# A change to a kernel

A Trainium2 kernel in raw Bass for eight cores. Each change is traced through the code before it is run; then its result is given, and at the end why.

## The inputs

The reference program's inputs, by name, type and shape, before any split over the cores:

~~~text
x: float32 [2, 512, 128]
cond_1024: float32 [2, 128]
L0_cond_w_q: float32 [128, 128]
L0_cond_b_q: float32 [128]
L0_cond_w_k: float32 [128, 128]
L0_cond_b_k: float32 [128]
L0_cond_w_v: float32 [128, 128]
L0_cond_b_v: float32 [128]
L0_cond_w_o: float32 [128, 128]
L0_cond_b_o: float32 [128]
L0_cond_w_f1: float32 [128, 512]
L0_cond_b_f1: float32 [512]
L0_cond_w_f2: float32 [512, 128]
L0_cond_b_f2: float32 [128]
L0_cond_w_ada: float32 [128, 768]
L0_cond_b_ada: float32 [768]
L0_ffn_wqkv: float32 [2, 128, 1536]
L0_ffn_q_scale: float32 [2, 64]
L0_ffn_k_scale: float32 [2, 64]
L0_ffn_wo: float32 [2, 512, 128]
L0_ffn_ln_g: float32 [2, 128]
L0_ffn_ln_b: float32 [2, 128]
L0_ffn_w1: float32 [2, 128, 682]
L0_ffn_b1: float32 [2, 682]
L0_ffn_w2: float32 [2, 341, 128]
L0_ffn_b2: float32 [2, 128]
~~~

## The kernel

This version passes the check below. Parts that the changes do not touch are left out, as marked.

~~~python
import math
from contextlib import ExitStack
import concourse.bass as bass
from concourse import mybir
F32 = mybir.dt.float32
F16 = mybir.dt.float16
BF16 = mybir.dt.bfloat16
I32 = mybir.dt.int32
ALU = mybir.AluOpType
ACT = mybir.ActivationFunctionType
AXX = mybir.AxisListType.X
P = 128
CORES_PER_BATCH = 4
WARM = 14
WIN = 64
QK_SCALE = 8.0
HALO = 2 * (WIN + 2)
EPS = 1e-7
# ... lines 19 to 24 stand in the diff
SMALL_NORM = 1 / 32
SMALL_RATIO = math.atanh(SMALL_NORM) / SMALL_NORM
HEADS, LOCAL_DIM, LOCAL_HEADS, DIM, FF, DEPTH = 16, 64, 8, 128, 512, 2
INNER = LOCAL_DIM * LOCAL_HEADS
HID = int(DIM * 4 * 2 / 3)
HID_CHUNKS = [(c, min(P, HID - c)) for c in range(0, HID, P)]
NH = len(HID_CHUNKS)
GROUPS = HEADS // 4
FF_CHUNKS = FF // P
LOCAL_TILES = 2
WINDOWS = LOCAL_TILES * 2 - 1
QUERIES = WINDOWS * WIN
FEW = 32
FF_WIDE = 2 * DIM + 1
PACKS = {
    "ada": (("cond", 1), ("b_ada", 6), ("w_ada", 6 * DIM)),
    "eye": (("eye", P),),
# ... lines 42 to 49 stand in the diff
    T = S // P
    TQ = LOCAL_TILES
    SQ = TQ * P
    H, HD, G = HEADS, D // HEADS, GROUPS
# ... lines 54 to 59 stand in the diff
    KEYS = [slice(0, SQ), slice(WIN, SQ)]
    ASKS = [slice(WIN, SQ), slice(P - FEW, SQ)]
    FFN = [slice(WIN, P), slice(P - FEW, P)]
    ASKED = [slice(0, QN), slice(WIN - FEW, QN)]
    LATE = slice(WIN - FEW, WIN)
# ... lines 65 to 69 left out
    with ExitStack() as ctx:
        def sb(name, shape, dt=F32):
            return ctx.enter_context(nc.sbuf_tensor(name, shape, dt))
        bank = ctx.enter_context(nc.psum_tensor("bank", [P, 8, 512], F32))
        def bk(i, n=512, at=0):
            return bank[:, i, at:at + n]
        parts = {}
# ... lines 77 to 89 left out
        w_o, b_o = parts["w_o"], parts["b_o"]
        b_f2 = parts["b_f2"]
# ... lines 92 to 105 stand in the diff
        b1 = [parts["b1", l].rearrange("p (k c) -> p k c", k=2) for l in range(DEPTH)]
        ln = [parts["ln", l] for l in range(DEPTH)]
        b2 = [parts["b2", l] for l in range(DEPTH)]
        eye_h = sb("eye_h", [P, P], F16)
        eye_b = sb("eye_b", [P, P], BF16)
        mask_b = sb("mask_b", [P, NW, P], BF16)
# ... lines 112 to 117 stand in the diff
            n = math.prod(sizes.values()) // (4 // mybir.dt.size(dt))
            a = room[:, at[0]:at[0] + n]
            at[0] += n
            return (a if dt == F32 else a.bitcast(dt)).rearrange(f"p ({pattern}) -> p {pattern}", **sizes)
        in_attention, in_layers = [0], [0]
# ... lines 123 to 131 left out
        root = sb("root", [P, 3, n_heads + n_all])
# ... lines 133 to 159 left out
        fixed = sb("fixed", [P, D + 1])
# ... lines 161 to 178 stand in the diff
        few_probs_T = sb("few_probs_T", [P, 2, P])
        p_loc = sb("p_loc", [P, NW, PAIRS, P])
# ... lines 181 to 184 left out
        gate_T = sb("gate_T", [P, NH, SQ])
        names = """warm_s x_in_0 x_in_1 x_in_2 x_in_3 ada_in eye_in pre_in post_in local_in layer_in_0 layer_in_1 out_s eyes zero_s
# ... lines 187 to 193 stand in the diff
        QKV = (2, 3, 4, 5)
        IDLE = 5
        KT, QT = (0, 2, 4, 5), (6, 7)
# ... lines 197 to 216 stand in the diff
        def twice(a):
            return a.rearrange("p t h d -> p (t h) d").unsqueeze(2).to_broadcast([P, a.shape[1] * H, 2, HD])
# ... lines 219 to 237 left out
        def _(pool):
# ... lines 239 to 273 left out
            for t in range(T):
                pool_v.tensor_tensor(v_aug[:, t, :, 0:HD], u_kv[:, t, 1, :, :],
                                     kv_f[:, t, 1, :].unsqueeze(2).to_broadcast([P, H, HD]), ALU.mult).then_inc(q["v_s"], 1)
            pool.wait_ge(q["high_s"], 3)
            ks = four(k_split[:, T // 2:])
            pool_v.tensor_tensor(ks[:, :, 1:4:2, :], twice(k_f[:, T // 2:]), ks[:, :, 0:3:2, :], ALU.subtract).then_inc(q["late_split_s"], 1)
# ... lines 280 to 288 stand in the diff
            few_roots(sml[:, 4, 0:TQ], sml[:, 1, 0:TQ], 0.5)
# ... lines 290 to 293 left out
                few_roots(sml[:, 7, 0:TQ], sml[:, 6, 0:TQ], -0.5)
# ... lines 295 to 310 stand in the diff
                    pool_v.tensor_tensor(sml[:, 5, t:t + 1], sml[:, 1, t:t + 1], powers[-0.5], ALU.pow).then_inc(q["lstd_s"], 1)
        @block.tensor
        def _(pe):
            mm, tr = nc.tensor.matmul, nc.tensor.transpose
# ... lines 315 to 317 left out
            pe.wait_ge(q["warm_s"], 1)
# ... lines 319 to 445 left out
            def tokens_T(l, t):
                pe.wait_ge(q["x_s"], l * TQ + t + 1)
                x_l = x_layer[:, l]
                at = KEYS[l].start if t == 0 else 0
                mm(bk(L_HS[t], P - at, at)[0:64], x_l[:, t, 0:64], eye_f[:, at:P], start=True, stop=True, skip_group_check=True)
                last = mm(bk(L_HS[t], P - at, at)[64:P], x_l[:, t, 64:D], shift[:, t, at:P], start=True, stop=(t == 0), skip_group_check=True)
# ... lines 452 to 543 stand in the diff
                        to = 2 * (j % 2) + j // 2
# ... lines 545 to 548 left out
            def few_out(l):
                pe.wait_ge(q["lo_s"], l * NW + 1)
                for a in range(2):
                    last = mm(bk(W_OT[0], WIN, a * WIN), o_loc[WIN:P, 0, 2 * a:2 * a + 2, :].rearrange("p r d -> p (r d)"),
# ... lines 553 to 558 stand in the diff
                last.then_inc(q["lpT_mm"], 1)
            def window_values(l, j):
# ... lines 561 to 567 stand in the diff
                    pe.wait_ge(q["lpT_act"], l + 1)
# ... lines 569 to 603 left out
            def down(l, t):
                cols = FFN[l] if t == 0 else slice(0, P)
                for c, (c0, cn) in enumerate(HC):
                    pe.wait_ge(q["lff_s"], (l * TQ + t) * NH + c + 1)
# ... lines 608 to 610 left out
            pe.wait_ge(q["local_in"], 16)
# ... lines 612 to 638 stand in the diff
                    window_values(l, 0)
# ... lines 640 to 667 left out
        def _(act):
# ... lines 669 to 732 left out
            ac(hT[:, 0:P], bk(H2T[0], P), ACT.Copy).then_inc(q["h2T_act"], 1)
            act.wait_ge(q["a_s"], TQ)
            for t in range(TQ):
# ... lines 736 to 765 stand in the diff
                ac(pT_loc[:, j, :, :].rearrange("p r c -> p (r c)"), bk(W_PT[j]), ACT.Copy).then_inc(q["lpT_act"], 1)
            def few_out_T(l):
                act.wait_ge(q["loT_mm"], l * NW + 1)
                ac(oT_loc[:, 0, :, :, P - FEW:P], bk(W_OT[0], 4 * FEW).rearrange("p (a r c) -> p r a c", r=2, a=2), ACT.Copy).then_inc(q["loT_s"], 1)
            def window_out_T(l, j):
                act.wait_ge(q["loT_mm"], l * NW + j + 1)
# ... lines 772 to 774 left out
            def norm_T(l, t):
                act.wait_ge(q["lhT_mm"], l * TQ + t + 1)
                ac(hT[:, FFN[l]], bk(F_HT[t], P)[:, FFN[l]], ACT.Identity, scale=ln[l][:, 0:1], bias=ln[l][:, 1:2]).then_inc(q["lhT_act"], 1)
            def gate(l, t):
                act.wait_ge(q["lg_mm"], l * TQ + t + 1)
                cols = FFN[l] if t == 0 else slice(0, P)
                for c, (c0, cn) in enumerate(HC):
                    ac(gate_T[0:cn, c, t * P + cols.start:t * P + cols.stop], bank[0:cn, F_GATE[t], c * P + cols.start:c * P + cols.stop], ACT.Gelu,
                       bias=b1[l][0:cn, 1, c:c + 1]).then_inc(q["lgate_s"], 1)
            act.wait_ge(q["zero_s"], 5)
# ... lines 785 to 798 stand in the diff
                    few_exp(l)
# ... lines 800 to 813 left out
        def _(dve):
# ... lines 815 to 822 left out
            def link(ins):
                after(mark(ins))
            def tt(o, a, b, op):
                link(v.tensor_tensor(o, a, b, op))
            def ts(o, a, s1, op0, s2=None, op1=ALU.bypass):
                link(v.tensor_scalar(o, a, s1, s2, op0, op1))
            def stt(o, a, sc, b, op0, op1):
                link(v.scalar_tensor_tensor(o, a, sc, b, op0, op1))
# ... lines 831 to 876 left out
            def inverse_std(n, step, moments_at, meanwhile=None):
# ... lines 878 to 902 left out
                roots_in()
# ... lines 904 to 909 stand in the diff
                tt(ada_col[:, :], bk(ADA, 2), parts["b_ada"][:, 0:2], ALU.add)
                v.tensor_scalar(ada_col[:, 1:2], ada_col[:, 1:2], 1.0, None, ALU.add).then_inc(q["ada_s"], 1)
            inverse_std(T, 1, moments_at)
            for t in range(T):
                v.tensor_scalar(xn[:, t, :], x_in[:, t, :], mean_var[:, t, 0:1], sml[:, 4, t:t + 1], ALU.subtract, ALU.mult).then_inc(q["xn_s"], 1)
# ... lines 915 to 1087 left out
            def done(t, ins):
# ... lines 1089 to 1159 stand in the diff
            def few_normalise(l):
                dve.wait_ge(q["lpv_mm"], l * NW + 1)
# ... lines 1162 to 1165 left out
            def window_probs_T(l, j):
                dve.wait_ge(q["lpT_mm"], l * NW + j + 1)
# ... lines 1168 to 1201 left out
            def gated(l, t):
                dve.wait_ge(q["la_mm"], l * TQ + t + 1)
                cols = FFN[l] if t == 0 else slice(0, P)
                for c, (c0, cn) in enumerate(HC):
                    dve.wait_ge(q["lgate_s"], (l * TQ + t) * NH + c + 1)
                    to = gate_T[0:cn, c, t * P + cols.start:t * P + cols.stop]
                    v.scalar_tensor_tensor(to, bank[0:cn, F_HID[t], c * P + cols.start:c * P + cols.stop], b1[l][0:cn, 0, c:c + 1], to,
                                           ALU.add, ALU.mult).then_inc(q["lff_s"], 1)
            def add_feed_forward(l, t):
                ready(t)
                rows = FFN[l] if t == 0 else slice(0, P)
# ... lines 1213 to 1227 stand in the diff
                    window_max(l, 0)
                else:
# ... lines 1230 to 1235 stand in the diff
                    window_normalise(l, 0)
# ... lines 1237 to 1262 left out
def _constants(first, S):
# ... lines 1264 to 1266 left out
    half = np.arange(0, LOCAL_DIM, 2, dtype=f)
    inv = (f(1.0) / f(10000.0) ** (half / f(LOCAL_DIM))).astype(f)
# ... lines 1269 to 1272 left out
    power = (t - S // 2) / f(WIN // 2)
# ... lines 1274 to 1283 stand in the diff
    masks = [np.where((c >= i) & (c <= i + WIN) & ((s + c >= 0) | (s + WIN + i < 0)), f(0), f(-1e30)) for s in start]
    i = np.arange(P)[:, None] % FEW
    c = np.arange(FEW)[None, :]
# ... lines 1287 to 1305 stand in the diff
            shift[tile, to - 1, to] = first + tile * P + to != 0
    shift[2, P - 1, 0] = 1
    return rope_k, rope_q, np.concatenate(masks, 1).astype(f), shift.transpose(1, 0, 2).reshape(P, -1), gather, spread, pick, few_mask, few_pick
def _pack(name, fields):
    import numpy as np
    return np.ascontiguousarray(np.concatenate([np.asarray(fields[field]).reshape(P, n) for field, n in PACKS[name]], 1))
def kernel(**inputs):
# ... lines 1313 to 1318 left out
    B, S, D = x.shape
    n_local = LOCAL_TILES * P
    rows = lambda b: np.broadcast_to(b.reshape(1, -1), (P, b.size))
    cond, ffn = (lambda n: a["L0_cond_" + n]), (lambda n: a["L0_ffn_" + n])
    eye = np.eye(P, dtype=np.float32)
    ff_chunks = np.concatenate([cond("w_f1").T.reshape(-1, P, D), cond("w_f2").reshape(-1, P, D), cond("b_f1").reshape(-1, P, 1)], 2).transpose(1, 0, 2)
    shared = {
# ... lines 1326 to 1330 left out
        "post": _pack("post", {
# ... lines 1332 to 1349 stand in the diff
    maps, own = [], []
    for b in range(B):
        for c in range(CORES_PER_BATCH):
            n = rest if c else first_rows
            first = first_rows + c * rest - n_local
            rope_k, rope_q, masks, shift, gather, spread, pick, few_mask, few_pick = _constants(first, S)
# ... lines 1356 to 1363 left out
    args = [nc.dram_tensor(f"in_{n}", maps[0][n].shape, _mybir.dt.from_np(maps[0][n].dtype), kind="ExternalInput").ap()
            for n in ("x", "ada", "eye", "pre", "post", "local", "layer")]
    args.append(nc.dram_tensor("out_0", (n_local, D), _mybir.dt.float32, kind="ExternalOutput").ap())
# ... lines 1367 to 1370 left out
~~~

## The check

Each version is built for the chip and then run in the instruction-level simulator with its race detector on. The run must end, and the outputs must be finite and agree with the reference within bounds. A version can fail by a data race, a semaphore race, a deadlock, NaN or inf, wrong values, a read of memory that it has not written, or a refusal by the build. The simulator fills memory that was never written with NaN and refuses most reads of bytes that still belong to an earlier tile.

## Change 1, to the kernel above

~~~diff
--- before.py
+++ after.py
@@ -19,6 +19,8 @@
 MAX_TANH = 0.99998998641967773438
 MAX_ARTANH = 0.5 * math.log((1 + MAX_TANH) / (1 - MAX_TANH))
 EXP_SCALE_BITS = 12
+NORM_FLOOR = 1e-12
+NEWTON = -0.5
 RSQRT_MAGIC = 0x5F1A3FF9
 RSQRT_A1, RSQRT_B1 = -3.1810379028320312, 2.9611756801605225
 RSQRT_A2, RSQRT_B2 = -0.677375078201294, 0.9602981805801392
@@ -42,8 +44,8 @@
     "pre": (("w_kvq", 3 * DIM), ("b_kvq", 3 * DIM), ("b_row", 4 * DIM)),
     "post": (("w_o", DIM), ("b_o", DIM), ("ff", FF_CHUNKS * FF_WIDE), ("b_f2", DIM)),
     "local": (("rope_k", 2 * LOCAL_TILES * P), ("rope_q", 2 * QUERIES), ("scales", DEPTH * 4), ("masks", WINDOWS * P), ("few_mask", FEW), ("few_pick", LOCAL_HEADS), ("shift", 3 * P),
-              ("gather", LOCAL_HEADS // 2 * 32), ("spread", LOCAL_HEADS // 2 * P), ("pick", 2 * WINDOWS * LOCAL_HEADS // 2)),
-    "layer": (("wqkv", 3 * INNER), ("wqk_half", 2 * INNER), ("wo", INNER // P * DIM), ("w1", 2 * HID), ("w2", NH * DIM), ("b1", 2 * NH), ("ln", 2), ("b2", DIM)),
+              ("gather", LOCAL_HEADS // 4 * 32), ("spread", LOCAL_HEADS // 4 * P), ("pick", 2 * WINDOWS * LOCAL_HEADS // 2)),
+    "layer": (("wqkv", 3 * INNER), ("wo", INNER // P * DIM), ("w1", 2 * HID), ("w2", NH * DIM), ("b1", 2 * NH), ("ln", 2), ("b2", DIM)),
 }
 def adaln_ffn_kernel(nc, x, ada_pack, eye_pack, pre_pack, post_pack, local_pack, layer_pack, out):
     S, D = x.shape
@@ -54,6 +56,7 @@
     FC = FF_CHUNKS
     LD, LH = LOCAL_DIM, LOCAL_HEADS
     PAIRS = LH // 2
+    FOURS, HALF = LH // 4, LD // 2
     HC = HID_CHUNKS
     NW = WINDOWS
     QN = QUERIES
@@ -92,14 +95,13 @@
         ff = parts["ff"].rearrange("p (c n) -> p c n", c=FC)
         rope = [parts[n].rearrange("p (k t) -> p k t", k=2) for n in ("rope_q", "rope_k")]
         scales = parts["scales"].rearrange("p (l k) -> p l k", l=DEPTH)
-        gather = parts["gather"].rearrange("p (r m) -> p r m", r=PAIRS)
-        spread = parts["spread"].rearrange("p (r m) -> p r m", r=PAIRS)
+        gather = parts["gather"].rearrange("p (g m) -> p g m", g=FOURS)
+        spread = parts["spread"].rearrange("p (g m) -> p g m", g=FOURS)
         pick = parts["pick"].rearrange("p (a n) -> p a n", a=2)
         masks = parts["masks"]
         few_pick = parts["few_pick"].rearrange("p (j g) -> p j g", g=2)
         shift = parts["shift"].rearrange("p (k m) -> p k m", k=3)
         wqkv = [parts["wqkv", l] for l in range(DEPTH)]
-        wqk_half = [parts["wqk_half", l] for l in range(DEPTH)]
         wo = [parts["wo", l].rearrange("p (c n) -> p c n", n=D) for l in range(DEPTH)]
         w1 = [parts["w1", l] for l in range(DEPTH)]
         w2 = [parts["w2", l].rearrange("p (c n) -> p c n", n=D) for l in range(DEPTH)]
@@ -112,6 +114,7 @@
         few_mask_b = sb("few_mask_b", [P, FEW], BF16)
         half_powers = sb("half_powers", [P, 2])
         ones_col = sb("ones_col", [P, 1])
+        tiny_col = sb("tiny_col", [P, 1])
         warm = sb("warm", [P, P], F16)
         room = sb("room", [P, 9 * 1024])
         def carve(at, pattern, dt=F32, **sizes):
@@ -161,18 +164,20 @@
         x_layer = sb("x_layer", [P, DEPTH + 1, TQ, D])
         x_between = sb("x_between", [P, DEPTH, TQ, D])
         hs_T = sb("hs_T", [P, SQ])
-        rope_l = [[sb(f"rope_{n}{l}", [P, 2, m]) for n, m in (("q", QN), ("k", SQ))] for l in range(DEPTH)]
-        q_terms = carve(in_layers, "r i t", r=PAIRS, i=2, t=QN)
-        k_terms = carve(in_layers, "r i t", r=PAIRS, i=2, t=SQ)
-        q_sq = carve(in_layers, "r t", r=PAIRS, t=QN)
-        k_sq = carve(in_layers, "r t", r=PAIRS, t=SQ)
-        k_rot = carve(in_layers, "r t", r=PAIRS, t=SQ)
-        qk_norm = sb("qk_norm", [P, 2 * WIN])
-        qk_inv = sb("qk_inv", [P, 2 * WIN])
+        rope_l = [[sb(f"rope_{n}{l}", [P, 2, 2, m]) for n, m in (("q", QN), ("k", SQ))] for l in range(DEPTH)]
+        q_terms = carve(in_layers, "g o i t", g=FOURS, o=2, i=2, t=QN)
+        k_terms = carve(in_layers, "g o i t", g=FOURS, o=2, i=2, t=SQ)
+        q_sq = carve(in_layers, "g i t", g=FOURS, i=2, t=QN)
+        k_sq = carve(in_layers, "g i t", g=FOURS, i=2, t=SQ)
+        k_rot = carve(in_layers, "g o t", g=FOURS, o=2, t=SQ)
+        norm_log = sb("norm_log", [P, 2, WIN])
+        norm_guess = sb("norm_guess", [P, 2, WIN])
+        norm_miss = sb("norm_miss", [P, 2, WIN])
+        norm_inv = sb("norm_inv", [P, 2, WIN])
         q_inv = sb("q_inv", [P, NW * PAIRS])
         v_loc = sb("v_loc", [P, NW, LH, LD + 1])
-        q_loc = sb("q_loc", [P, PAIRS, QN])
-        k_loc = sb("k_loc", [P, PAIRS, SQ])
+        q_loc = sb("q_loc", [P, FOURS, 2, QN])
+        k_loc = sb("k_loc", [P, FOURS, 2, SQ])
         less_max = sb("less_max", [P, NW, PAIRS])
         less_logit = sb("less_logit", [P, NW, PAIRS])
         few_probs = sb("few_probs", [P, 2, FEW])
@@ -187,7 +192,7 @@
         cond_rep_s ada_mm ada_s dve_step ln_num ln_den xn_s xT_mm hT_s hsq_s hn_mm square_s root_s power_s lvar_s lstd_s cut_s ucut_s u_pool qkv_mm u_s usq_s head_s v_s kq_f_s high_s split_s late_split_s
         qT_mm kT_mm qT_act qT_dve kT_act kT_dve scores_mm probs_s pv_mm oraw_s oturn_mm otok_s oT_mm oT_s wo_mm asq_s gated_s tanh_in tanh_s a_s
         h2_s h2T_mm h2T_act h2T_dve fold_mm fold_s b1rep_s fixed_mm fixed_s ff_mm x_s rope_s
-        lT_mm lT_act lT_dve lk_mm lq_mm lv_mm lksq_s lqsq_s lkterms_s lqterms_s lkrot_s lqrot_s lkn_mm lqn_mm lqkinv_s lkb_mm lkeys_s lpick_mm lqinv_s lv_s lvmid_s
+        lT_mm lT_act lT_dve lk_mm lq_mm lv_mm lksq_s lqsq_s lkterms_s lqterms_s lkrot_s lqrot_s lkn_mm lqn_mm lklog_s lqlog_s lkguess_s lqguess_s lkinv_s lqinv2_s lkb_mm lkeys_s lpick_mm lqinv_s lv_act lv_dve lvmid_s
         ls_mm lmax_s lp_s lpT_mm lpT_act lpT_dve lpv_mm lo_s loT_mm loT_s lwo_mm lx1_s lsh_mm lhn_s lhT_mm lhT_act lhT_dve lg_mm la_mm lgate_s lff_s lf2_mm""".split()
         q = {n: ctx.enter_context(nc.semaphore(n)) for n in names}
         ADA, ROW, XT, NORMS = 7, 0, (6, 1), 7
@@ -197,20 +202,25 @@
         TURN, HEADS_T = 6, 5
         WO, H2T, FEED, FED = 7, (4, 5), (0, 1), 2
         FOLD, FIXED, SPARE = 1, 0, 3
-        of_tile = [range(4 * t, 4 * t + 4) for t in range(TQ)]
-        each = lambda i: [of_tile[t][i] for t in range(TQ)]
         L_HS = (7, 5)
-        L_K, L_Q = (0, 1, 2, 3), (4, 6, 5, 7)
-        L_KN, L_V, L_KB, L_QI = 0, (1, 2), (4, 5, 6, 7), 3
-        W_S, W_PT, W_PV, W_OT = (0, 1, 2), (4, 5, 6), (0, 1, 2), (4, 5, 6)
+        L_K, L_Q = (0, 1), (2, 3)
+        L_V, L_KB = L_K, (4, 5, 6, 7)
+        L_KN, L_QN, L_QI = (4, 256), (1, 0), (7, 256)
+        W_S, W_PT, W_PV, W_OT = ((2, 3), (4, 5), (6, 7)), (0, 1, 2), (3, 4, 6), (0, 1, 2)
         W_WO = (W_OT[0], W_OT[2])
-        F_GATE, F_HID, F_UP, F_OUT, F_HT = each(0), each(1), each(2), each(2), each(3)
+        F_GATE, F_HID, F_UP, F_OUT, F_HT = (3, 0), (4, 1), (6, 2), (6, 2), (5, 7)
         size = lambda s: s.stop - s.start
         chunks = [range(k.start // WIN, SQ // WIN) for k in KEYS]
         keys_up_to = lambda l, c: sum(len(chunks[i]) for i in range(l)) + chunks[l].index(c) + 1
         EXPS = [(PAIRS, PAIRS, PAIRS), (2, PAIRS, PAIRS)]
         exps_up_to = lambda l, j, r: sum(sum(EXPS[i]) for i in range(l)) + sum(EXPS[l][:j]) + r + 1
         whole = lambda l, j: j > 0 or l == 0
+        def normals(place, cols=WIN):
+            b, at = place
+            return bk(b, cols, at)
+        def scores_of(j):
+            b = W_S[j][0]
+            return bank[:, b:b + 2, 0:2 * P].rearrange("p b (g c) -> p b g c", g=FOURS)
         Q_ACT = ((0, 3), (1, 3), (0, 2))
         def turned_f16(b):
             return bk(b, G * P // 2).bitcast(F16).rearrange("p (g t) -> p g t", g=G)
@@ -280,9 +290,10 @@
             pool.wait_ge(q["local_in"], 16)
             for l in range(DEPTH):
                 for x in range(2):
-                    for k in range(2):
-                        pool_v.tensor_scalar(rope_l[l][x][:, k, :], rope[x][:, k, :], scales[:, l, 2 * x + k:2 * x + k + 1], None,
-                                             ALU.mult).then_inc(q["rope_s"], 1)
+                    for o in range(2):
+                        for i in range(2):
+                            pool_v.tensor_scalar(rope_l[l][x][:, o, i, :], rope[x][:, abs(o - i), :], scales[:, l, 2 * x + i:2 * x + i + 1],
+                                                 -1.0 if i > o else 1.0, ALU.mult, ALU.mult).then_inc(q["rope_s"], 1)
             pool.wait_ge(q["square_s"], 4)
             few_roots(sml[:, 16:18, 0:TQ], sml[:, 14:16, 0:TQ], -0.5)
             pool.wait_ge(q["square_s"], 5)
@@ -295,16 +306,16 @@
             pool.wait_ge(q["square_s"], 9)
             few_roots(sml[:, 16:18, 0:TQ], sml[:, 14:16, 0:TQ], -0.5)
             for l in range(DEPTH):
-                for r in range(PAIRS):
-                    pool.wait_ge(q["lkterms_s"], l * PAIRS + r + 1)
-                    pool_v.tensor_tensor(k_rot[:, r, KEYS[l]], k_terms[:, r, 0, KEYS[l]], k_terms[:, r, 1, KEYS[l]], ALU.add).then_inc(q["lkrot_s"], 1)
-                for r in range(PAIRS):
-                    pool.wait_ge(q["lqterms_s"], l * PAIRS + r + 1)
-                    pool_v.tensor_tensor(q_loc[:, r, ASKED[l]], q_terms[:, r, 0, ASKED[l]], q_terms[:, r, 1, ASKED[l]], ALU.add).then_inc(q["lqrot_s"], 1)
+                for g in range(FOURS):
+                    pool.wait_ge(q["lkterms_s"], l * FOURS + g + 1)
+                    pool_v.tensor_tensor(k_rot[:, g, :, KEYS[l]], k_terms[:, g, :, 0, KEYS[l]], k_terms[:, g, :, 1, KEYS[l]], ALU.add).then_inc(q["lkrot_s"], 1)
+                for g in range(FOURS):
+                    pool.wait_ge(q["lqterms_s"], l * FOURS + g + 1)
+                    pool_v.tensor_tensor(q_loc[:, g, :, ASKED[l]], q_terms[:, g, :, 0, ASKED[l]], q_terms[:, g, :, 1, ASKED[l]], ALU.add).then_inc(q["lqrot_s"], 1)
                 for t in range(TQ):
                     half = slice(WIN, P) if t == 0 else slice(0, WIN)
-                    pool.wait_ge(q["lqrot_s"], (l + 1) * PAIRS)
-                    pool.wait_ge(q["lv_s"], l * TQ + t + 1)
+                    pool.wait_ge(q["lqrot_s"], (l + 1) * FOURS)
+                    pool.wait_ge(q[("lv_act", "lv_dve")[t]], l + 1)
                     pool_v.tensor_copy(v_loc[half, 1, :, 0:LD], v_loc[half, 2 * t, :, 0:LD]).then_inc(q["lvmid_s"], 1)
                 for t in range(TQ):
                     pool.wait_ge(q["lvar_s"], l * TQ + t + 1)
@@ -452,92 +463,112 @@
                 if t:
                     last = mm(bk(L_HS[t], P)[64:P], x_l[:, t - 1, 64:D], shift[:, 2, :], start=False, stop=True, skip_group_check=True)
                 last.then_inc(q["lT_mm"], 1)
-            def keys(l, r):
-                if r == 0:
+            def keys(l, g):
+                if g == 0:
                     pe.wait_ge(q[f"layer_in_{l}"], 16)
                     pe.wait_ge(q["lT_act"], l + 1)
                     pe.wait_ge(q["lT_dve"], l + 1)
-                for i, w in enumerate((wqkv, wqk_half)):
-                    last = mm(bk(L_K[r], size(KEYS[l]), i * size(KEYS[l])), w[l][:, INNER + r * P:INNER + (r + 1) * P], hs_T[:, KEYS[l]], start=True, stop=True)
+                n = size(KEYS[l])
+                for i in range(2):
+                    at = INNER + (2 * g + i) * P
+                    last = mm(bk(L_K[g], n, i * n), wqkv[l][:, at:at + P], hs_T[:, KEYS[l]], start=True, stop=True)
                 last.then_inc(q["lk_mm"], 1)
-            def queries(l, r):
-                for i, w in enumerate((wqkv, wqk_half)):
-                    last = mm(bk(L_Q[r], size(ASKS[l]), i * size(ASKS[l])), w[l][:, r * P:(r + 1) * P], hs_T[:, ASKS[l]], start=True, stop=True)
+            def queries(l, g):
+                n = size(ASKS[l])
+                for i in range(2):
+                    at = (2 * g + i) * P
+                    last = mm(bk(L_Q[g], n, i * n), wqkv[l][:, at:at + P], hs_T[:, ASKS[l]], start=True, stop=True)
                 last.then_inc(q["lq_mm"], 1)
             def values(l, t):
-                pe.wait_ge(q["lkterms_s"], l * PAIRS + L_K.index(L_V[t]) + 1)
+                if t == 0:
+                    pe.wait_ge(q["lkterms_s"], (l + 1) * FOURS)
+                    pe.wait_ge(q["lksq_s"], (l + 1) * FOURS)
+                else:
+                    pe.wait_ge(q["lqinv2_s"], l + 1)
                 mm(bk(L_V[t]), hs_T[:, t * P:(t + 1) * P], wqkv[l][:, 2 * INNER:], start=True, stop=True).then_inc(q["lv_mm"], 1)
             def key_norms(l):
-                pe.wait_ge(q["lkterms_s"], l * PAIRS + L_K.index(L_KN) + 1)
-                for r in range(PAIRS):
-                    pe.wait_ge(q["lksq_s"], l * PAIRS + r + 1)
-                    for c in chunks[l]:
-                        last = mm(bank[32 * c:32 * c + 32, L_KN, 0:WIN], gather[:, r, :], k_sq[:, r, c * WIN:(c + 1) * WIN],
-                                  start=(r == 0), stop=(r == PAIRS - 1), skip_group_check=True)
+                b, to = L_KN
+                for n, g in enumerate((1, 0)):
+                    pe.wait_ge(q["lksq_s"], l * FOURS + n + 1)
+                    for i in range(2):
+                        for c in range(P // 32):
+                            last = mm(bank[32 * c:32 * c + 32, b, to:to + WIN], gather[:, g, :], k_sq[:, g, i, c * WIN:(c + 1) * WIN],
+                                      start=(n == 0 and i == 0), stop=(n == 1 and i == 1), skip_group_check=True)
                 last.then_inc(q["lkn_mm"], 1)
             def query_norms(l):
-                for r in range(PAIRS):
-                    pe.wait_ge(q["lqsq_s"], l * PAIRS + r + 1)
-                    for c in range(P // 32):
-                        at = min(c, NW - 1) * WIN
-                        skip = ASKED[l].start if c == 0 else 0
-                        last = mm(bank[32 * c:32 * c + 32, L_KN, WIN + skip:2 * WIN], gather[:, r, :], q_sq[:, r, at + skip:at + WIN],
-                                  start=(r == 0), stop=(r == PAIRS - 1), skip_group_check=True)
+                b, to = L_QN
+                pe.wait_ge(q["lkterms_s"], (l + 1) * FOURS)
+                for g in range(FOURS):
+                    pe.wait_ge(q["lqsq_s"], l * FOURS + g + 1)
+                    for i in range(2):
+                        for c in range(P // 32):
+                            at = min(c, NW - 1) * WIN
+                            last = mm(bank[32 * c:32 * c + 32, b, to:to + WIN], gather[:, g, :], q_sq[:, g, i, at:at + WIN],
+                                      start=(g == 0 and i == 0), stop=(g == 1 and i == 1), skip_group_check=True)
                 last.then_inc(q["lqn_mm"], 1)
             def key_scales(l):
-                pe.wait_ge(q["lqterms_s"], (l + 1) * PAIRS)
-                pe.wait_ge(q["lqkinv_s"], l + 1)
-                for r in range(PAIRS):
+                pe.wait_ge(q["lkinv_s"], l + 1)
+                for g in range(FOURS):
                     for c in chunks[l]:
                         rows = slice(32 * c, 32 * c + 32)
-                        last = mm(bk(L_KB[c], WIN, r * WIN), spread[rows, r, :], qk_inv[rows, 0:WIN], start=True, stop=True, skip_group_check=True)
+                        last = mm(bk(L_KB[c], WIN, g * WIN), spread[rows, g, :], norm_inv[rows, 0, :], start=True, stop=True, skip_group_check=True)
                 last.then_inc(q["lkb_mm"], 1)
             def query_scales(l):
-                pe.wait_ge(q["lkterms_s"], l * PAIRS + L_K.index(L_QI) + 1)
+                pe.wait_ge(q["lqinv2_s"], l + 1)
+                pe.wait_ge(q["lkeys_s"], keys_up_to(l, SQ // WIN - 1))
                 asked = slice(0 if whole(l, 0) else PAIRS, NW * PAIRS)
+                b, to = L_QI
                 for a in range(2):
-                    last = mm(bank[WIN * a:WIN * a + WIN, L_QI, asked], qk_inv[:, WIN:2 * WIN], pick[:, a, asked],
+                    last = mm(bank[WIN * a:WIN * a + WIN, b, to + asked.start:to + asked.stop], norm_inv[:, 1, :], pick[:, a, asked],
                               start=True, stop=True, skip_group_check=True)
                 if not whole(l, 0):
                     for j in range(4):
-                        last = mm(bank[32 * j:32 * j + 32, L_QI, 0:2], qk_inv[:, WIN + LATE.start:WIN + LATE.stop], few_pick[:, j, :],
+                        last = mm(bank[32 * j:32 * j + 32, b, to:to + 2], norm_inv[:, 1, LATE], few_pick[:, j, :],
                                   start=True, stop=True, skip_group_check=True)
                 last.then_inc(q["lpick_mm"], 1)
             def window_mask(l, j):
                 if l == 0 and j == 0:
                     pe.wait_ge(q["eyes"], 3)
-                if j:
-                    pe.wait_ge(q["lv_s"], l * TQ + L_V.index(W_S[j]) + 1)
-                mm(bk(W_S[j]), eye_b[:, :], mask_b[:, j, :].unsqueeze(1).to_broadcast([P, PAIRS, P]), start=True, stop=False)
+                if j == 0:
+                    pe.wait_ge(q["lqterms_s"], (l + 1) * FOURS)
+                else:
+                    pe.wait_ge(q["lkeys_s"], keys_up_to(l, 2 * j - 1))
+                if j == 2:
+                    pe.wait_ge(q["lqinv_s"], l + 1)
+                for b in W_S[j]:
+                    mm(bk(b, 2 * P), eye_b[:, :], mask_b[:, j, :].unsqueeze(1).to_broadcast([P, 2, P]), start=True, stop=False)
             def window_scores(l, j):
-                pe.wait_ge(q["lqrot_s"], (l + 1) * PAIRS)
+                pe.wait_ge(q["lqrot_s"], (l + 1) * FOURS)
                 pe.wait_ge(q["lkeys_s"], keys_up_to(l, j + 1))
-                for r in range(PAIRS):
-                    for a in range(2):
-                        head = slice(WIN * a, WIN * a + WIN)
-                        last = mm(bank[head, W_S[j], r * P:(r + 1) * P], q_loc[head, r, j * WIN:(j + 1) * WIN],
-                                  k_loc[head, r, j * WIN:j * WIN + P], start=False, stop=(r == PAIRS - 1))
+                for g in range(FOURS):
+                    for i in range(2):
+                        for h in range(4):
+                            a, dims = h % 2, slice(HALF * h, HALF * h + HALF)
+                            last = mm(bank[WIN * a:WIN * a + WIN, W_S[j][h // 2], g * P:(g + 1) * P], q_loc[dims, g, i, j * WIN:(j + 1) * WIN],
+                                      k_loc[dims, g, i, j * WIN:j * WIN + P], start=False, stop=(g == 1 and i == 1))
                 last.then_inc(q["ls_mm"], 1)
             def few_mask(l):
                 pe.wait_ge(q["eyes"], 4)
-                mm(bk(W_S[0], 2 * FEW), eye_b[:, :], few_mask_b[:, :].unsqueeze(1).to_broadcast([P, 2, FEW]), start=True, stop=False)
+                pe.wait_ge(q["lqterms_s"], (l + 1) * FOURS)
+                mm(bk(W_S[0][0], 2 * FEW), eye_b[:, :], few_mask_b[:, :].unsqueeze(1).to_broadcast([P, 2, FEW]), start=True, stop=False)
             def few_scores(l):
-                pe.wait_ge(q["lqrot_s"], (l + 1) * PAIRS)
+                pe.wait_ge(q["lqrot_s"], (l + 1) * FOURS)
                 pe.wait_ge(q["lkeys_s"], keys_up_to(l, 1))
-                for g in range(2):
-                    for j in range(4):
-                        r, a = 2 * g + j // 2, j % 2
-                        head = slice(WIN * a, WIN * a + WIN)
-                        last = mm(bank[32 * j:32 * j + 32, W_S[0], g * FEW:(g + 1) * FEW], q_loc[head, r, LATE],
-                                  k_loc[head, r, P - FEW:P], start=False, stop=(g == 1))
+                for g in range(FOURS):
+                    for i in range(2):
+                        for h in range(4):
+                            dims = slice(HALF * h, HALF * h + HALF)
+                            last = mm(bank[32 * h:32 * h + 32, W_S[0][0], g * FEW:(g + 1) * FEW], q_loc[dims, g, i, LATE],
+                                      k_loc[dims, g, i, P - FEW:P], start=False, stop=(g == 1 and i == 1))
                 last.then_inc(q["ls_mm"], 1)
             def few_transpose(l):
+                pe.wait_ge(q["lv_act"], l + 1)
                 for g in range(2):
                     pe.wait_ge(q["lp_s"], exps_up_to(l, 0, g))
                     last = mm(bank[P - FEW:P, W_PT[0], g * P:(g + 1) * P], few_probs[:, g, :], eye_f, start=True, stop=True, skip_group_check=True)
                 last.then_inc(q["lpT_mm"], 1)
             def few_values(l):
-                pe.wait_ge(q["lv_s"], l * TQ + 1)
+                pe.wait_ge(q["lv_act"], l + 1)
                 pe.wait_ge(q["lpT_dve"], l * 2 + 1)
                 for g in range(2):
                     for j in range(4):
@@ -553,6 +584,8 @@
                               eye_f[WIN:P, WIN:P], start=True, stop=True, skip_group_check=True)
                 last.then_inc(q["loT_mm"], 1)
             def window_transpose(l, j):
+                if j < 2:
+                    pe.wait_ge(q[("lv_act", "lv_dve")[j]], l + 1)
                 for r in range(PAIRS):
                     pe.wait_ge(q["lp_s"], exps_up_to(l, j, r))
                     last = tr(bank[:, W_PT[j], r * P:(r + 1) * P], p_loc[:, j, r, :], eye_f)
@@ -561,7 +594,7 @@
                 if j == 1:
                     pe.wait_ge(q["lvmid_s"], (l + 1) * TQ)
                 else:
-                    pe.wait_ge(q["lv_s"], l * TQ + j // 2 + 1)
+                    pe.wait_ge(q[("lv_act", "lv_dve")[j // 2]], l + 1)
                 if j < 2:
                     pe.wait_ge(q["lpT_dve"], l * 2 + j + 1)
                 else:
@@ -612,27 +645,26 @@
             for l in range(DEPTH):
                 tokens_T(l, 0)
                 tokens_T(l, 1)
-                for r in range(PAIRS):
-                    keys(l, r)
-                for r in range(PAIRS):
-                    queries(l, r)
+                for g in range(FOURS):
+                    keys(l, g)
+                for g in range(FOURS):
+                    queries(l, g)
                 key_norms(l)
+                values(l, 0)
                 query_norms(l)
-                values(l, 0)
-                values(l, 1)
                 key_scales(l)
                 if whole(l, 0):
                     window_mask(l, 0)
-                    query_scales(l)
                     window_scores(l, 0)
                 else:
                     few_mask(l)
-                    query_scales(l)
                     few_scores(l)
+                query_scales(l)
                 window_mask(l, 1)
                 window_scores(l, 1)
                 window_mask(l, 2)
                 window_scores(l, 2)
+                values(l, 1)
                 if whole(l, 0):
                     window_transpose(l, 0)
                     window_transpose(l, 1)
@@ -736,30 +768,40 @@
                 last = ac(junk_act[:, 2 + t, :], a_sb[:, t, :], ACT.Square, accum_out=sml[:, 10, t:t + 1])
             last.then_inc(q["asq_s"], 1)
             tanh(2)
-            def key_squares(l, r):
-                act.wait_ge(q["lk_mm"], l * PAIRS + r + 1)
-                ac(k_sq[:, r, KEYS[l]], bk(L_K[r], size(KEYS[l])), ACT.Square).then_inc(q["lksq_s"], 1)
-            def query_squares(l, r):
-                act.wait_ge(q["lq_mm"], l * PAIRS + r + 1)
-                ac(q_sq[:, r, ASKED[l]], bk(L_Q[r], size(ASKS[l])), ACT.Square).then_inc(q["lqsq_s"], 1)
-            def values(l, t):
-                act.wait_ge(q["lv_mm"], l * TQ + t + 1)
-                ac(v_loc[:, 2 * t, :, 0:LD], bk(L_V[t]).rearrange("p (h d) -> p h d", d=LD), ACT.Copy).then_inc(q["lv_s"], 1)
+            def key_squares(l, g):
+                act.wait_ge(q["lk_mm"], l * FOURS + g + 1)
+                if g == 0:
+                    act.wait_ge(q["lkterms_s"], l * FOURS + 1)
+                n = size(KEYS[l])
+                ac(k_sq[:, g, :, KEYS[l]], bk(L_K[g], 2 * n).rearrange("p (i t) -> p i t", i=2), ACT.Square).then_inc(q["lksq_s"], 1)
+            def query_squares(l, g):
+                act.wait_ge(q["lq_mm"], l * FOURS + g + 1)
+                n = size(ASKS[l])
+                ac(q_sq[:, g, :, ASKED[l]], bk(L_Q[g], 2 * n).rearrange("p (i t) -> p i t", i=2), ACT.Square).then_inc(q["lqsq_s"], 1)
+            def guess(l, x):
+                done, log, out = (("lkn_mm", "lklog_s", "lkguess_s"), ("lqn_mm", "lqlog_s", "lqguess_s"))[x]
+                act.wait_ge(q[done], l + 1)
+                ac(norm_log[:, x, :], normals((L_KN, L_QN)[x]), ACT.Ln, bias=tiny_col[:, 0:1]).then_inc(q[log], 1)
+                act.wait_ge(q[log], l + 1)
+                ac(norm_guess[:, x, :], norm_log[:, x, :], ACT.Exp, scale=-0.5).then_inc(q[out], 1)
+            def values(l):
+                act.wait_ge(q["lv_mm"], l * TQ + 1)
+                ac(v_loc[:, 0, :, 0:LD], bk(L_V[0]).rearrange("p (h d) -> p h d", d=LD), ACT.Copy).then_inc(q["lv_act"], 1)
             def window_exp(l, j):
                 act.wait_ge(q["lqinv_s"], l + 1)
                 act.wait_ge(q["lmax_s"], l * NW + j + 1)
                 to = p_loc[:, j, :, :].rearrange("p r (k c) -> p r k c", k=2)
                 if j % 2 == 1:
                     to = to[:, :, ::-1, :]
-                S4 = bk(W_S[j]).rearrange("p (r k c) -> p r k c", r=PAIRS, k=2)
                 for r in range(PAIRS):
-                    ac(to[:, r], S4[:, r], ACT.Exp, bias=less_logit[:, j, r:r + 1],
+                    S = bk(W_S[j][r % 2], P, r // 2 * P).rearrange("p (k c) -> p k c", k=2)
+                    ac(to[:, r], S, ACT.Exp, bias=less_logit[:, j, r:r + 1],
                        scale=q_inv[:, j * PAIRS + r:j * PAIRS + r + 1]).then_inc(q["lp_s"], 1)
             def few_exp(l):
                 act.wait_ge(q["lqinv_s"], l + 1)
                 act.wait_ge(q["lmax_s"], l * NW + 1)
                 for g in range(2):
-                    ac(few_probs[:, g, :], bk(W_S[0], FEW, g * FEW), ACT.Exp, bias=less_logit[:, 0, g:g + 1],
+                    ac(few_probs[:, g, :], bk(W_S[0][0], FEW, g * FEW), ACT.Exp, bias=less_logit[:, 0, g:g + 1],
                        scale=q_inv[:, g:g + 1]).then_inc(q["lp_s"], 1)
             def window_probs_T(l, j):
                 act.wait_ge(q["lpT_mm"], l * NW + j + 1)
@@ -785,14 +827,14 @@
             for l in range(DEPTH):
                 act.wait_ge(q["lT_mm"], l * TQ + 1)
                 ac(hs_T[:, KEYS[l].start:P], bk(L_HS[0], P)[:, KEYS[l].start:P], ACT.Copy).then_inc(q["lT_act"], 1)
-                for r in range(PAIRS):
-                    key_squares(l, r)
-                for r in range(PAIRS):
-                    query_squares(l, r)
-                if l:
-                    nc.scalar.preload_act_table(ACT.Exp)
-                values(l, 0)
-                values(l, 1)
+                nc.scalar.preload_act_table_set("natural_log_exp_and_others")
+                for g in (1, 0):
+                    key_squares(l, g)
+                for g in range(FOURS):
+                    query_squares(l, g)
+                guess(l, 0)
+                values(l)
+                guess(l, 1)
                 if whole(l, 0):
                     window_exp(l, 0)
                 else:
@@ -904,6 +946,7 @@
                 tt(r(4), r(4), r(5), ALU.mult)
             v.memset(warm[:, :], 1.0).then_inc(q["warm_s"], 1)
             v.memset(ones_col[:, :], 1.0)
+            v.memset(tiny_col[:, :], 1e-30).then_inc(q["warm_s"], 1)
             moments_at = moments(x_in, T, arrived=[q[f"x_in_{t}"] for t in range(T)])
             def adaln_columns():
                 dve.wait_ge(q["ada_mm"], 1)
@@ -1089,71 +1132,50 @@
                 step_of[t] = mark(ins)
             def ready(t):
                 after(step_of[t])
-            scratch = lambda t, i, n: root[:, i, WIN * t:WIN * t + n]
-            def guess(t, y, a):
-                ready(t)
-                done(t, v.tensor_scalar(y.bitcast(I32), a.bitcast(I32), -0.5, float(RSQRT_MAGIC), ALU.mult, ALU.add))
-            def quadratics(t, n):
-                ready(t)
-                f, u, w = (scratch(t, i, n) for i in range(3))
-                v.scalar_tensor_tensor(u, f, RSQRT_A1, f, ALU.add, ALU.mult)
-                done(t, v.scalar_tensor_tensor(w, f, RSQRT_A2, f, ALU.add, ALU.mult))
-            def first_quadratic(t, y, n):
-                ready(t)
-                u = scratch(t, 1, n)
-                done(t, v.scalar_tensor_tensor(u, u, RSQRT_B1, y, ALU.add, ALU.mult))
-            def second_quadratic(t, y, n):
-                ready(t)
-                done(t, v.scalar_tensor_tensor(y, scratch(t, 2, n), RSQRT_B2, scratch(t, 1, n), ALU.add, ALU.mult))
             def second_tokens(l):
                 dve.wait_ge(q["lT_mm"], (l + 1) * TQ)
                 v.tensor_copy(hs_T[:, P:SQ], bk(L_HS[1], P)).then_inc(q["lT_dve"], 1)
-            def key_terms(l, r):
-                dve.wait_ge(q["lksq_s"], l * PAIRS + r + 1)
-                v.tensor_tensor(k_terms[:, r, :, KEYS[l]], bk(L_K[r], 2 * size(KEYS[l])).rearrange("p (i t) -> p i t", i=2), rope_l[l][1][:, :, KEYS[l]],
-                                ALU.mult).then_inc(q["lkterms_s"], 1)
-            def query_terms(l, r):
-                dve.wait_ge(q["lqsq_s"], l * PAIRS + r + 1)
-                v.tensor_tensor(q_terms[:, r, :, ASKED[l]], bk(L_Q[r], 2 * size(ASKS[l])).rearrange("p (i t) -> p i t", i=2), rope_l[l][0][:, :, ASKED[l]],
-                                ALU.mult).then_inc(q["lqterms_s"], 1)
-            def square_of_guess(t, y, n):
-                ready(t)
-                done(t, v.tensor_tensor(scratch(t, 0, n), y, y, ALU.mult))
-            def miss_of_guess(t, a, n):
-                ready(t)
-                done(t, v.tensor_tensor(scratch(t, 0, n), scratch(t, 0, n), a, ALU.mult))
-            def lengths(l):
-                n = 2 * WIN
-                dve.wait_ge(q["lkn_mm"], l + 1)
-                dve.wait_ge(q["lqn_mm"], l + 1)
-                done(0, v.tensor_scalar(qk_norm[:, :], bk(L_KN, n), 1e-24, None, ALU.max))
-                guess(0, qk_inv[:, :], qk_norm[:, :])
-                square_of_guess(0, qk_inv[:, :], n)
-                miss_of_guess(0, qk_norm[:, :], n)
-                quadratics(0, n)
-                first_quadratic(0, qk_inv[:, :], n)
-                ready(0)
-                v.scalar_tensor_tensor(qk_inv[:, :], scratch(0, 2, n), RSQRT_B2, scratch(0, 1, n), ALU.add, ALU.mult).then_inc(q["lqkinv_s"], 1)
+            def key_terms(l, g):
+                dve.wait_ge(q["lk_mm"], l * FOURS + g + 1)
+                if g:
+                    dve.wait_ge(q["lksq_s"], l * FOURS + 1)
+                n = size(KEYS[l])
+                x = bk(L_K[g], 2 * n).rearrange("p (i t) -> p i t", i=2).unsqueeze(1).to_broadcast([P, 2, 2, n])
+                v.tensor_tensor(k_terms[:, g, :, :, KEYS[l]], x, rope_l[l][1][:, :, :, KEYS[l]], ALU.mult).then_inc(q["lkterms_s"], 1)
+            def query_terms(l, g):
+                dve.wait_ge(q["lqsq_s"], l * FOURS + g + 1)
+                n = size(ASKS[l])
+                x = bk(L_Q[g], 2 * n).rearrange("p (i t) -> p i t", i=2).unsqueeze(1).to_broadcast([P, 2, 2, n])
+                v.tensor_tensor(q_terms[:, g, :, :, ASKED[l]], x, rope_l[l][0][:, :, :, ASKED[l]], ALU.mult).then_inc(q["lqterms_s"], 1)
+            def newton(l, x):
+                y, t = norm_guess[:, x, :], norm_miss[:, x, :]
+                dve.wait_ge(q[("lkguess_s", "lqguess_s")[x]], l + 1)
+                ts(y, y, 1 / NORM_FLOOR, ALU.min)
+                stt(t, normals((L_KN, L_QN)[x]), NORM_FLOOR ** 2, y, ALU.max, ALU.mult)
+                tt(t, t, y, ALU.mult)
+                v.scalar_tensor_tensor(norm_inv[:, x, :], t, 3.0, y, ALU.subtract, ALU.mult).then_inc(q[("lkinv_s", "lqinv2_s")[x]], 1)
             def query_scales(l):
                 dve.wait_ge(q["lpick_mm"], l + 1)
-                v.tensor_copy(q_inv[:, :], bk(L_QI, NW * PAIRS)).then_inc(q["lqinv_s"], 1)
+                v.tensor_copy(q_inv[:, :], normals(L_QI, NW * PAIRS)).then_inc(q["lqinv_s"], 1)
             def unit_keys(l, c):
                 dve.wait_ge(q["lkb_mm"], l + 1)
-                dve.wait_ge(q["lkrot_s"], (l + 1) * PAIRS)
+                dve.wait_ge(q["lkrot_s"], (l + 1) * FOURS)
                 at = slice(c * WIN, (c + 1) * WIN)
-                v.tensor_tensor(k_loc[:, :, at], k_rot[:, :, at], bk(L_KB[c], PAIRS * WIN).rearrange("p (r t) -> p r t", r=PAIRS),
-                                ALU.mult).then_inc(q["lkeys_s"], 1)
+                inv = bk(L_KB[c], FOURS * WIN).rearrange("p (g t) -> p g t", g=FOURS).unsqueeze(2).to_broadcast([P, FOURS, 2, WIN])
+                v.tensor_tensor(k_loc[:, :, :, at], k_rot[:, :, :, at], inv, ALU.mult).then_inc(q["lkeys_s"], 1)
             def window_max(l, j):
                 dve.wait_ge(q["ls_mm"], l * NW + j + 1)
-                S4 = bk(W_S[j]).rearrange("p (r c) -> p r c", r=PAIRS)
-                link(v.tensor_reduce(less_max[:, j, :], S4, AXX, ALU.max, negate=True))
+                link(v.tensor_reduce(less_max[:, j, :].rearrange("p (g b) -> p b g", b=2), scores_of(j), AXX, ALU.max, negate=True))
                 dve.wait_ge(q["lqinv_s"], l + 1)
                 v.tensor_tensor(less_logit[:, j, :], less_max[:, j, :], q_inv[:, j * PAIRS:(j + 1) * PAIRS], ALU.mult).then_inc(q["lmax_s"], 1)
             def few_max(l):
                 dve.wait_ge(q["ls_mm"], l * NW + 1)
-                link(v.tensor_reduce(less_max[:, 0, 0:2], bk(W_S[0], 2 * FEW).rearrange("p (g c) -> p g c", g=2), AXX, ALU.max, negate=True))
+                link(v.tensor_reduce(less_max[:, 0, 0:2], bk(W_S[0][0], 2 * FEW).rearrange("p (g c) -> p g c", g=2), AXX, ALU.max, negate=True))
                 dve.wait_ge(q["lqinv_s"], l + 1)
                 v.tensor_tensor(less_logit[:, 0, 0:2], less_max[:, 0, 0:2], q_inv[:, 0:2], ALU.mult).then_inc(q["lmax_s"], 1)
+            def late_values(l):
+                dve.wait_ge(q["lv_mm"], (l + 1) * TQ)
+                v.tensor_copy(v_loc[:, 2, :, 0:LD], bk(L_V[1]).rearrange("p (h d) -> p h d", d=LD)).then_inc(q["lv_dve"], 1)
             def few_probs_turned(l):
                 dve.wait_ge(q["lpT_mm"], l * NW + 1)
                 v.tensor_copy(few_probs_T[P - FEW:P, :, :].rearrange("p g c -> p (g c)"), bk(W_PT[0], 2 * P)[P - FEW:P]).then_inc(q["lpT_dve"], 1)
@@ -1213,15 +1235,18 @@
                 to = x_layer[rows, l + 1, t, :]
                 dve.wait_ge(q["lf2_mm"], l * TQ + t + 1)
                 v.tensor_tensor(to, to, bk(F_OUT[t], D, SQ)[rows], ALU.add).then_inc(q["x_s"], 1)
-            dve.wait_ge(q["rope_s"], 4 * DEPTH)
+            dve.wait_ge(q["rope_s"], 8 * DEPTH)
             for l in range(DEPTH):
                 second_tokens(l)
-                for r in range(PAIRS):
-                    key_terms(l, r)
-                for r in range(PAIRS):
-                    query_terms(l, r)
-                lengths(l)
-                for c in chunks[l]:
+                for g in range(FOURS):
+                    key_terms(l, g)
+                query_terms(l, 0)
+                newton(l, 0)
+                query_terms(l, 1)
+                for c in chunks[l][:2]:
+                    unit_keys(l, c)
+                newton(l, 1)
+                for c in chunks[l][2:]:
                     unit_keys(l, c)
                 query_scales(l)
                 if whole(l, 0):
@@ -1230,6 +1255,7 @@
                     few_max(l)
                 window_max(l, 1)
                 window_max(l, 2)
+                late_values(l)
                 if whole(l, 0):
                     window_probs_T(l, 0)
                     window_probs_T(l, 1)
@@ -1274,10 +1300,9 @@
     sc = (base[None, :] ** power[:, None]).astype(f)
     sc = np.concatenate([sc, sc], -1)
     cos, sin = np.cos(fr).astype(f), np.sin(fr).astype(f)
-    sign = np.concatenate([-np.ones(LOCAL_DIM // 2, f), np.ones(LOCAL_DIM // 2, f)])
-    by_dim = lambda a: np.tile(a.astype(f).T, (2, 1))
-    rope_k = np.concatenate([by_dim(cos / sc), by_dim(sign * sin / sc)], 1)
-    rope_q = np.concatenate([by_dim((cos * sc)[WIN:]), by_dim((sign * sin * sc)[WIN:])], 1)
+    by_dim = lambda a: np.tile(a.astype(f).T[:LOCAL_DIM // 2], (4, 1))
+    rope_k = np.concatenate([by_dim(cos / sc), by_dim(sin / sc)], 1)
+    rope_q = np.concatenate([by_dim((cos * sc)[WIN:]), by_dim((sin * sc)[WIN:])], 1)
     i = np.arange(P)[:, None] % WIN
     c = np.arange(P)[None, :]
     start = [first + j * WIN for j in range(WINDOWS)]
@@ -1287,19 +1312,19 @@
     late = first + P - FEW
     few_mask = np.where((c <= i) & ((late + c >= 0) | (late + i < 0)), f(0), f(-1e30)).astype(f)
     pairs = LOCAL_HEADS // 2
-    gather, spread = np.zeros((P, pairs, 32), f), np.zeros((P, pairs, P), f)
-    for r in range(pairs):
-        for a in range(2):
-            gather[a * LOCAL_DIM:(a + 1) * LOCAL_DIM, r, 2 * r + a::LOCAL_HEADS] = 1
-            spread[2 * r + a::32, r, a * LOCAL_DIM:(a + 1) * LOCAL_DIM] = 1
+    gather, spread = np.zeros((P, pairs // 2, 32), f), np.zeros((P, pairs // 2, P), f)
+    for head in range(LOCAL_HEADS):
+        g, dims = head // 4, slice(head % 4 * LOCAL_DIM // 2, (head % 4 + 1) * LOCAL_DIM // 2)
+        gather[dims, g, head::LOCAL_HEADS] = 1
+        spread[head::32, g, dims] = NEWTON
     pick = np.zeros((P, 2, WINDOWS, pairs), f)
     for a in range(2):
         for j in range(WINDOWS):
             for r in range(pairs):
-                pick[32 * j + 2 * r + a, a, j, r] = QK_SCALE
+                pick[32 * j + 2 * r + a, a, j, r] = NEWTON * QK_SCALE
     few_pick = np.zeros((P, 4, 2), f)
     for h in range(LOCAL_HEADS):
-        few_pick[h, h % 4, h // 4] = QK_SCALE
+        few_pick[h, h % 4, h // 4] = NEWTON * QK_SCALE
     shift = np.zeros((3, P, P), f)
     for tile in range(LOCAL_TILES):
         for to in range(1, P):
@@ -1332,18 +1357,18 @@
             "w_o": cond("w_o"), "b_o": rows(cond("b_o")), "ff": ff_chunks, "b_f2": rows(cond("b_f2"))}),
     }
     layers = []
-    half_turned = lambda w: w.reshape(DIM, -1, 2, LOCAL_DIM // 2)[:, :, ::-1].reshape(DIM, -1)
-    swap = lambda s: np.concatenate([s[LOCAL_DIM // 2:], s[:LOCAL_DIM // 2]])
+    by_half = lambda w: w.reshape(DIM, -1, 4, 2, LOCAL_DIM // 2).transpose(0, 1, 3, 2, 4).reshape(DIM, -1)
     scales = []
     for l in range(DEPTH):
         pad = NH * P - HID
         b1 = np.pad(ffn("b1")[l].reshape(2, HID), ((0, 0), (0, pad))).reshape(2 * NH, P).T
         w2 = np.pad(ffn("w2")[l], ((0, pad), (0, 0))).reshape(NH, P, D).transpose(1, 0, 2)
         wo = ffn("wo")[l].reshape(2, 2, 2, LOCAL_DIM, D).transpose(1, 3, 0, 2, 4)
-        layers.append(_pack("layer", {"wqkv": ffn("wqkv")[l], "wqk_half": half_turned(ffn("wqkv")[l][:, :2 * INNER]), "wo": wo, "w1": ffn("w1")[l], "w2": w2, "b1": b1,
+        wqkv = np.concatenate([by_half(ffn("wqkv")[l][:, :2 * INNER]), ffn("wqkv")[l][:, 2 * INNER:]], 1)
+        layers.append(_pack("layer", {"wqkv": wqkv, "wo": wo, "w1": ffn("w1")[l], "w2": w2, "b1": b1,
                                       "ln": np.stack([ffn("ln_g")[l], ffn("ln_b")[l]], 1), "b2": rows(ffn("b2")[l])}))
         qs, ks = ffn("q_scale")[l], ffn("k_scale")[l]
-        scales += [np.tile(s, 2) for s in (qs, swap(qs), ks, swap(ks))]
+        scales += [np.tile(s, 4) for half in (qs, ks) for s in half.reshape(2, -1)]
     shared["layer"] = np.stack(layers)
     rest = n_local - HALO
     first_rows = S - (CORES_PER_BATCH - 1) * rest
~~~

### Trace

1. The hunks, in order.
- Constants: `NORM_FLOOR`, `NEWTON`. Packs: `wqk_half` is gone, `gather` and `spread` shrink. Names `FOURS`=2, `HALF`=32.
- Tiles: `tiny_col`, four-way `rope_l`, reshaped `q_terms` to `k_rot`, and the `norm_*` tiles in place of `qk_norm` and `qk_inv`.
- Semaphores: `lqkinv_s` and `lv_s` leave; eight arrive.
- Banks: all layer maps are relabelled.
- Pool: 16 rope products, FOURS loops, `lv_act`/`lv_dve` waits.
- PE: half-head layout; `values(l, 1)` moves behind the scores.
- ACT: squares of g=1 first, Ln and Exp guess, an activation table preload.
- DVE: `newton`, reordered terms, `late_values`.
- Host: weights, rope, gather, spread, pick and scales rearranged.

2. Space. `rope_l` grows by (384+512)·4·2 = 7168 bytes and the norm tiles by 1024; the packs lose 8192+256+1024 bytes. The carve totals stay 1536+2048+768+1024+1024 = 6400 words. Usage falls, apart from one column. Semaphores grow by six; the visible lists stay far below the 256 the Trainium skill gives on its architecture page.

3. Does the head layout agree end to end? `by_half` puts column (2g+i)·128+32h+d at head 4g+h, half i, and `keys` takes `INNER + (2 * g + i) * P`. Rope: output o=0 is x0·cos·s0 − x1·sin·s1 and o=1 is x0·sin·s0 + x1·cos·s1, from `abs(o - i)` and the sign `i > o`. `scales` lists the q halves, then the k halves, matching 2x+i. Both halves of cos and of `sc` repeat, so taking the first 32 rows loses nothing. Scores for head 4g+h go to partitions 64(h%2), bank h//2, columns g·128. With r=2g+h//2 this is `W_S[j][r % 2]` at `r // 2 * P`, as the exp reads it. `less_max` viewed as `p b g` stores at r=2g+b. The layouts agree.

4. Are norms right? `gather` gives each quadrant eight heads repeated four times; g and i accumulate. `spread[head::32]` uses one copy. Newton yields (a·y²−3)·y, and the factor −0.5 in `spread`, `pick` and `few_pick` makes it y(1.5−0.5a·y²). For a=0: Ln(1e-30) and Exp give about 1e15, `min` makes 1e12, t becomes 1e-24·1e12·1e12 = 1, and the result is finite.

5. Does layer 1 read unwritten columns? `k_sq` columns 0:64 and `q_sq` columns 0:32 are not rewritten there. Layer 0 wrote 0:256 and 0:192, so the bytes are finite. Chunk 0 of the keys is skipped through `chunks[1]`=1..3, and queries use `LATE`=32:64 in window 0. In `q_inv`, columns 2:4 at bank 7 offsets 258:260 keep layer 0's values; the printed layer writes to bank 7 stay below 256, apart from `L_QI` itself. They are not used by `few_exp`, which reads 0:2.

6. Banks 0 and 1. DVE takes keys g=0 first; ACT's g=0 square waits for `lkterms_s` 2l+1. ACT takes g=1 first; DVE's g=1 waits for `lksq_s` 2l+1. No simultaneous access. `values(l, 0)` overwrites bank 0 after both counters reach 2(l+1). Query norms then take bank 1, already covered by those waits in PE order. `values(l, 1)` overwrites bank 1 after `lqinv2_s`, when Newton and, through `lqguess_s`, ACT have finished.

7. Banks 2 and 3 hold queries: DVE waits for `lqsq_s` per g, and the mask waits for all `lqterms_s`. Bank 4 at 256 holds key norms: `key_scales` waits for `lkinv_s`. Banks 4 and 5 are masked after key chunk 1 is consumed, banks 6 and 7 after chunk 3 and after `lqinv_s`. `query_scales` enters bank 7 only after every key chunk. These regions share banks, but each `start` meets no open accumulation that still needs its bits.

8. Does the tail map break a lifetime? Probability transposes use banks 0, 1, 2; the first two wait for `lv_act` and `lv_dve`. The third waits for exps of window 2, behind all window 0 reads of bank 2 on ACT, whose `lmax_s` also orders DVE. `W_PV`=(3,4,6) lies in scores already consumed, or, for bank 3 in layer 1, in queries already consumed. The feed-forward map sends old 0,1,2,3,4,5,6,7 to 3,4,6,5,0,1,2,7, with `W_PV` and `W_OT` carried along, so the orderings in unprinted lines keep their bank relations. The new `F_HT[0]`=5 was scores of window 1, read before its transpose.

9. Row tiles. Scores now use K=32 at rows 32h. In one bank, h=0 and h=1 write partitions 0–63 and 64–127; h=2 and h=3 use the next bank. The few scores use quadrant h for row tile h. The skill's PSUM page measures the collision for different row tiles in the same bank × quadrant, which does not occur. `key_scales` gives each row tile c its own bank. Stops fall at g=1, i=1, the last add for each region; start partitions 0/32/64/96 are legal tile positions.

10. Deadlock, layer 0. PE issues both key and query groups. DVE does key 0, ACT squares key 1 then key 0, DVE key 1. PE norms → ACT guess 0. DVE needs query square 0, which ACT issued before the guess, then newton 0. PE reaches `key_scales` after `query_norms`, which needs only the squares; ACT's `values` needs `lv_mm` 1, already issued. DVE query 1 frees the mask; unit keys 0 and 1 free scores 0; newton 1 needs guess 1. Unit keys 2 and 3, then `lpick_mm`, `lqinv_s`, the maxima and `late_values` follow. PE's `values(l, 1)` waits for nothing later. Layer 1 has `lkeys_s` targets 5, 6, 7 with increments 5..7. Pool reaches `lv_dve` after `lqrot_s` 4. No cycle.

11. Counts. `rope_s` gets 2·2·2·2=16 and DVE waits for 8·2. `lv_mm` reaches 2l+1 for ACT, 2l+2 for DVE. `warm_s` now reaches 2; PE's wait for 1 is met by the first of two increments from one FIFO engine. `tiny_col` is written at DVE's start; ACT's Ln comes behind `lkn_mm`, which follows many later DVE increments. DVE's in-order queue closes that.

12. Same-engine hazards. Ln → Exp has its own wait on `lklog_s`/`lqlog_s`. Newton's three middle steps go through `link`. Its PSUM use has one PSUM input and one SBUF input. The broadcast products have three free dimensions, like `twice` in the passing Pool line; the widths are 512 and 384, within a bank.

13. Do removed helpers leave users? `scratch`, `guess` and `quadratics` disappear from DVE, and `lv_s` from the names; every printed use is replaced. Lines 1168–1201 and 569–603 are left out, so nothing more can be claimed. The call `preload_act_table_set` with `natural_log_exp_and_others` names a set the skill says holds exp and ln; the builder method itself is not shown.

14. Weighing. No printed fault is found. The riskiest new access is the query-norm reuse of bank 1, closed by the waits for `lkterms_s` and `lksq_s` at `(l + 1) * FOURS` in `values(l, 0)` and, on the way out, by the `lqinv2_s` wait. The remaining doubt is unseen lines and the preload call. The forecast is that the version passes.

Verdict before the run: it passes the check (chance of passing: 82 in 100).

### Result

The version passed the check. It also gave the right result on a Trainium2 chip.

## Why change 1 passed

A near version produced NaN or inf:

~~~text
NonfiniteError: dt.float32@bank_set+2304:[[4096, 128], [1, 64]]_acted has 63 nan elements, 0.76904296875%
~~~

From that version to this one:

~~~diff
--- before.py
+++ after.py
@@ -492,5 +492,5 @@
                     pe.wait_ge(q["lksq_s"], l * FOURS + n + 1)
                     for i in range(2):
-                        for c in chunks[l]:
+                        for c in range(P // 32):
                             last = mm(bank[32 * c:32 * c + 32, b, to:to + WIN], gather[:, g, :], k_sq[:, g, i, c * WIN:(c + 1) * WIN],
                                       start=(n == 0 and i == 0), stop=(n == 1 and i == 1), skip_group_check=True)
@@ -504,6 +504,5 @@
                         for c in range(P // 32):
                             at = min(c, NW - 1) * WIN
-                            skip = ASKED[l].start if c == 0 else 0
-                            last = mm(bank[32 * c:32 * c + 32, b, to + skip:to + WIN], gather[:, g, :], q_sq[:, g, i, at + skip:at + WIN],
+                            last = mm(bank[32 * c:32 * c + 32, b, to:to + WIN], gather[:, g, :], q_sq[:, g, i, at:at + WIN],
                                       start=(g == 0 and i == 0), stop=(g == 1 and i == 1), skip_group_check=True)
                 last.then_inc(q["lqn_mm"], 1)
@@ -538,5 +537,5 @@
                     pe.wait_ge(q["lqinv_s"], l + 1)
                 for b in W_S[j]:
-                    mm(bk(b, 2 * P), eye_b[:, :], mask_b[:, j, :].unsqueeze(1).to_broadcast([P, 2, P]), start=True, stop=False, skip_group_check=True)
+                    mm(bk(b, 2 * P), eye_b[:, :], mask_b[:, j, :].unsqueeze(1).to_broadcast([P, 2, P]), start=True, stop=False)
             def window_scores(l, j):
                 pe.wait_ge(q["lqrot_s"], (l + 1) * FOURS)
@@ -547,5 +546,5 @@
                             a, dims = h % 2, slice(HALF * h, HALF * h + HALF)
                             last = mm(bank[WIN * a:WIN * a + WIN, W_S[j][h // 2], g * P:(g + 1) * P], q_loc[dims, g, i, j * WIN:(j + 1) * WIN],
-                                      k_loc[dims, g, i, j * WIN:j * WIN + P], start=False, stop=(i == 1), skip_group_check=True)
+                                      k_loc[dims, g, i, j * WIN:j * WIN + P], start=False, stop=(g == 1 and i == 1))
                 last.then_inc(q["ls_mm"], 1)
             def few_mask(l):
@@ -561,5 +560,5 @@
                             dims = slice(HALF * h, HALF * h + HALF)
                             last = mm(bank[32 * h:32 * h + 32, W_S[0][0], g * FEW:(g + 1) * FEW], q_loc[dims, g, i, LATE],
-                                      k_loc[dims, g, i, P - FEW:P], start=False, stop=(i == 1), skip_group_check=True)
+                                      k_loc[dims, g, i, P - FEW:P], start=False, stop=(g == 1 and i == 1))
                 last.then_inc(q["ls_mm"], 1)
             def few_transpose(l):
~~~

The weak spot is the square sums that ACT passes to `ACT.Ln`. `guess` reads `normals((L_KN, L_QN)[x])`, all 128 partitions by 64 columns, so every element must be a non-negative sum in both layers. `for c in range(P // 32)` in `key_norms` writes all four quadrants, and `query_norms` writes `to:to + WIN` with no skip. In layer 1 the unneeded inputs, `k_sq` columns 0:64 and `q_sq` columns 0:32, are layer 0's squares: finite and not negative.

The near version used `chunks[l]`, which is 1 to 3 in layer 1, so partitions 0 to 31 of the key norms kept older contents. The message's offset 2304 is 4·512+256, which is `L_KN = (4, 256)`, and 63 of 128·64 = 8192 elements is 0.769%. Layer 0 wrote that whole block, so memory never written is not the cause. Likely later layer 0 work in bank 4 left negative values there, and Ln of a negative number is NaN. The matmul that left them is not printed.

The query skip left a similar gap: 32 partitions by 32 columns in bank 1; its effect alone is not run. The old kernel also skipped these parts, but `1e-24, None, ALU.max` clamped stale values before the bit-trick guess, and no logarithm was taken.

The trace in hindsight. The forecast was right. The pass rests on step 5, which saw that the unrewritten `k_sq` and `q_sq` columns are finite. It did not say that Ln reads all 128 norm partitions, so all must be rewritten, and step 4 tried only a=0. Step 14 named bank 1's reuse as the riskiest access, not the key-norm block where the near version failed.

Step 1 is false in "all layer maps are relabelled": `L_HS = (7, 5)` is unchanged, and `L_KB` keeps banks 4, 5, 6 and 7. Step 10 is false in "query_norms, which needs only the squares": it also waits for `lkterms_s` at `(l + 1) * FOURS`. Step 12 is false in "Newton's three middle steps": the linked ones are the first three of four. Step 8 rested partly on left-out lines, and steps 13 and 14 left the preload call open; the build and the chip run settle that call.

To carry over. When a clamp before a reciprocal root gives way to a logarithm over a whole PSUM block, check in each layer that every partition and column the logarithm reads was rewritten with a non-negative value, the unused ones included.
